# A change to a kernel

A Trainium2 kernel in Tile for eight cores. Each change is traced through the code before it is run; then its result is given, and at the end why.

## The inputs

From the reference program:

~~~python
kernel_name = 'mk_vit_tower_d1_tok_img1024_r4_658b71'
~~~

The reference program's inputs, by name, type and shape, before any split over the cores:

~~~text
x: bfloat16 [32, 3, 64, 64]
L0_tok_W: bfloat16 [256, 768]
L0_tok_b: bfloat16 [256]
L0_attn_w_q: bfloat16 [256, 1024]
L0_attn_w_k: bfloat16 [256, 1024]
L0_attn_w_v: bfloat16 [256, 1024]
L0_attn_w_u: bfloat16 [1024, 256]
L0_attn_b_u: bfloat16 [256]
L0_ffn_router_weight: bfloat16 [32, 256]
L0_ffn_e_score_bias: bfloat16 [32]
L0_ffn_gate_up_proj: bfloat16 [32, 256, 256]
L0_ffn_down_proj: bfloat16 [32, 256, 128]
L0_ffn_shared_gate_w: bfloat16 [256, 256]
L0_ffn_shared_up_w: bfloat16 [256, 256]
L0_ffn_shared_down_w: bfloat16 [256, 256]
~~~

## The kernel

This version passes the check below.

~~~python
import concourse.bass as bass
from concourse import mybir
BF = mybir.dt.bfloat16
FH = mybir.dt.float16
F32 = mybir.dt.float32
I32 = mybir.dt.int32
ALU = mybir.AluOpType
ACT = mybir.ActivationFunctionType
AX = mybir.AxisListType
ENG = mybir.EngineType
GROUPS = [list(range(8))]
LN64 = 4.1588830833596715
def input_shard_spec():
    c = ("core_a", "core_b", "hbm")
    return {
        "x": (c, None, None, None),
        "L0_ffn_gate_up_proj": (c, None, None),
        "L0_ffn_down_proj": (c, None, None),
    }
def kernel(tc, ins, outs):
    nc = tc.nc
    out = outs[0]
    vcopy, scopy = nc.vector.tensor_copy, nc.scalar.copy
    with (
        tc.sbuf_pool(name="sb", bufs=1) as sb,
        tc.psum_pool(name="ps", bufs=6) as psp,
        tc.psum_pool(name="fp", bufs=1) as fpp,
        tc.psum_pool(name="wp", bufs=1) as wpp,
        tc.manual_schedule(engines={ENG.PE, ENG.Activation, ENG.DVE, ENG.SP, ENG.Pool}),
    ):
        def tile(shape, dt, name):
            return sb.tile(shape, dt, name=name)
        def ps(shape, dt=F32):
            return psp.tile(shape, dt, name="mm", tag="mm")
        def tp(shape, dt=BF):
            return psp.tile(shape, dt, name="tps", tag="mm")
        x_sb = tile([48, 4, 256], BF, "x_sb")
        nc.sync.dma_start(out=x_sb[:], in_=ins["x"][:, :, :, :].rearrange("b c (n r) w -> (c n) b (r w)", r=4))
        w_sb = tile([128, 2, 768], BF, "w_sb")
        wsrc = ins["L0_tok_W"][:, :].rearrange("(j p) f -> p j f", p=128)
        nc.scalar.dma_start(out=w_sb[:, 0], in_=wsrc[:, 0])
        nc.sync.dma_start(out=w_sb[:, 1], in_=wsrc[:, 1])
        b_sb = tile([1, 256], BF, "b_sb")
        nc.scalar.dma_start(out=b_sb[:], in_=ins["L0_tok_b"][:].unsqueeze(0))
        bu_sb = tile([1, 256], BF, "bu_sb")
        nc.scalar.dma_start(out=bu_sb[:], in_=ins["L0_attn_b_u"][:].unsqueeze(0))
        wqkv = {n: tile([128, 2, 1024], BF, "w" + n) for n in ("q", "k", "v")}
        wu = tile([128, 8, 256], BF, "wu")
        def load_w(n):
            nc.sync.dma_start(out=wqkv[n][:], in_=ins["L0_attn_w_" + n][:, :].rearrange("(j p) f -> p j f", p=128))
        load_w("q")
        load_w("k")
        nc.sync.dma_start(out=wu[:], in_=ins["L0_attn_w_u"][:, :].rearrange("(j p) f -> p j f", p=128))
        load_w("v")
        gu = tile([128, 8, 256], BF, "gu")
        nc.sync.dma_start(out=gu[:], in_=ins["L0_ffn_gate_up_proj"][:, :, :].rearrange("e (j p) h -> p (e j) h", p=128))
        r_sb = tile([32, 256], BF, "r_sb")
        nc.sync.dma_start(out=r_sb[:], in_=ins["L0_ffn_router_weight"][:, :])
        sh = {}
        for n in ("gate", "up", "down"):
            t = tile([128, 2, 256], BF, "sh_" + n)
            nc.sync.dma_start(out=t[:], in_=ins[f"L0_ffn_shared_{n}_w"][:, :].rearrange("(j p) f -> p j f", p=128))
            sh[n] = t
        dn = tile([128, 8, 128], BF, "dn")
        nc.sync.dma_start(out=dn[:], in_=ins["L0_ffn_down_proj"][:, :, :].rearrange("e (j p) i -> p (e j) i", p=128))
        eb_sb = tile([64, 32], BF, "eb_sb")
        nc.sync.dma_start(out=eb_sb[:], in_=ins["L0_ffn_e_score_bias"][:].partition_broadcast(64))
        nc.scalar.preload_act_table_set("natural_log_exp_and_others")
        zt = tile([128, 256], BF, "zt")
        nc.vector.memset(zt[:], 0.0)
        wps = wpp.tile([128, 256], F32, name="wps")
        def warm(n):
            for _ in range(n):
                nc.tensor.matmul(wps[:, 0:128], lhsT=zt[:, 0:128], rhs=zt[:, 0:128], start=True, stop=True)
        warm(18)
        ident = tile([128, 128], BF, "ident")
        nc.gpsimd.memset(ident[:], 1.0)
        nc.gpsimd.affine_select(out=ident[:], in_=ident[:], compare_op=ALU.is_equal, fill=0.0, base=0,
                                pattern=[[-1, 128]], channel_multiplier=1)
        qi = tile([128, 16], I32, "qi")
        ki = tile([128, 16], I32, "ki")
        nc.gpsimd.iota(qi[:], pattern=[[0, 16]], base=0, channel_multiplier=1)
        nc.gpsimd.iota(ki[:], pattern=[[1, 16]], base=0, channel_multiplier=0)
        own = tile([128, 4, 64], BF, "own")
        nc.gpsimd.memset(own[:], 1.0)
        nc.gpsimd.affine_select(out=own[:], in_=own[:], compare_op=ALU.is_ge, fill=0.0, base=0,
                                pattern=[[128, 4], [-8, 64]], channel_multiplier=1)
        nc.gpsimd.affine_select(out=own[:], in_=own[:], compare_op=ALU.is_ge, fill=0.0, base=7,
                                pattern=[[-128, 4], [8, 64]], channel_multiplier=-1)
        pblk = tile([128, 8, 64], FH, "pblk")
        nc.gpsimd.memset(pblk[:], 0.0)
        onesh = tile([128, 128], FH, "onesh")
        nc.vector.memset(onesh[:], 1.0 / 256.0)
        onesb = tile([128, 128], BF, "onesb")
        nc.vector.memset(onesb[:], 1.0 / 256.0)
        eps = tile([128, 1], F32, "eps")
        nc.vector.memset(eps[:], 1e-5)
        ln64 = tile([128, 1], F32, "ln64")
        nc.vector.memset(ln64[:], -LN64)
        ones1 = tile([1, 64], BF, "ones1")
        nc.vector.memset(ones1[:], 1.0)
        qblk = tile([128, 8, 4, 2, 16], FH, "qblk")
        nc.vector.memset(qblk[:], 0.0)
        identh = tile([128, 128], FH, "identh")
        vcopy(identh[:], ident[:])
        nc.vector.tensor_single_scalar(qi[:], qi[:], 15, op=ALU.bitwise_and)
        mask = tile([128, 16], BF, "mask")
        nc.vector.tensor_tensor(out=mask[:], in0=ki[:], in1=qi[:], op=ALU.is_gt)
        nc.vector.tensor_scalar_mul(mask[:], mask[:], -1.0e30)
        pid = nc.vector.partition_id()
        selc = tile([32, 4], BF, "selc")
        vcopy(selc[:], ident[0:32, bass.ds(pid * 4, 4)])
        sel = tile([32, 4, 128], BF, "sel")
        vcopy(sel[:], selc[:].unsqueeze(2).to_broadcast([32, 4, 128]))
        xps = [tp([128, 4, 4, 48]) for _ in range(2)]
        for u in range(2):
            for r in range(4):
                for b in range(4):
                    nc.tensor.transpose(xps[u][u * 64:u * 64 + 64, b, r, :], x_sb[:, b, r * 64:r * 64 + 64], ident[0:48, 0:48])
        xT = tile([128, 6, 64], BF, "xT")
        for u in range(2):
            sl = slice(u * 64, u * 64 + 64)
            src = xps[u][sl].rearrange("p b (r o) (c n) -> p o r c b n", o=2, c=3)
            dst = xT[sl].rearrange("p (r k) (b n) -> p r k b n", r=2, b=4)
            for h in range(2):
                vcopy(dst[:, h, 2 - 2 * u], src[:, 1 - u, h, 1])
                vcopy(dst[:, h, u:u + 2], src[:, u, h, 0:3:2])
        wT = tile([128, 6, 256], BF, "wT")
        for j in range(2):
            for g in range(2):
                t = tp([128, 3, 128])
                for i in range(3):
                    c = g * 3 + i
                    nc.tensor.transpose(t[:, i, :], w_sb[:, j, c * 128:(c + 1) * 128], ident[:])
                (vcopy if (j, g) == (1, 0) else scopy)(wT[:, g * 3:g * 3 + 3, j * 128:(j + 1) * 128], t[:])
        fin = fpp.tile([64, 256], F32, name="fin")
        nc.tensor.matmul(fin[:], lhsT=ones1[:], rhs=b_sb[:], start=True, stop=False)
        def fin_patch(c0, c1):
            for c in range(c0, c1):
                nc.tensor.matmul(fin[:], lhsT=xT[:, c, :], rhs=wT[:, c, :], start=False, stop=False)
        hT = ps([128, 2, 64])
        for j in range(2):
            nc.tensor.matmul(hT[:, j, :], lhsT=b_sb[:, j * 128:(j + 1) * 128], rhs=ones1[:], start=True, stop=False)
            for c in range(6):
                nc.tensor.matmul(hT[:, j, :], lhsT=wT[:, c, j * 128:(j + 1) * 128], rhs=xT[:, c, :], start=False, stop=c == 5)
        fin_patch(0, 2)
        hT16 = tile([128, 2, 64], FH, "hT16")
        vcopy(hT16[:], hT[:])
        mn = ps([128, 64])
        for k in range(2):
            nc.tensor.matmul(mn[:], lhsT=onesh[:], rhs=hT16[:, k, :], start=k == 0, stop=k == 1)
        xc = tile([128, 2, 64], FH, "xc")
        nc.vector.tensor_tensor(out=xc[:], in0=hT16[:], in1=mn[:].unsqueeze(1).to_broadcast([128, 2, 64]), op=ALU.subtract)
        buc = tile([1, 256], FH, "buc")
        bum = tile([1, 1], F32, "bum")
        nc.vector.tensor_reduce(out=bum[:], in_=bu_sb[:], axis=AX.X, op=ALU.add)
        nc.vector.tensor_scalar_mul(bum[:], bum[:], 1.0 / 256.0)
        nc.vector.tensor_scalar(out=buc[:], in0=bu_sb[:], scalar1=bum[:], scalar2=None, op0=ALU.subtract)
        hT32 = tile([128, 2, 64], F32, "hT32")
        scopy(hT32[:], hT[:])
        sq = tile([128, 2, 64], BF, "sq")
        nc.vector.tensor_tensor(out=sq[:], in0=xc[:], in1=xc[:], op=ALU.mult)
        sqd = tile([128, 2, 4, 2, 16], BF, "sqd")
        xcb = xc[:].rearrange("p k (b q) -> p (k b) q", b=4).unsqueeze(2).to_broadcast([128, 8, 2, 16])
        nc.gpsimd.tensor_tensor(out=sqd[:].rearrange("p k b r q -> p (k b) r q"), in0=xcb, in1=xcb, op=ALU.mult)
        fin_patch(2, 4)
        kT = tile([128, 8, 64], FH, "kT")
        qk = {}
        def proj(n, g):
            dst = ps([128, 4, 64])
            for p in range(4):
                a = g * 4 + p
                for k in range(2):
                    nc.tensor.matmul(dst[:, p, :], lhsT=wqkv[n][:, k, a * 128:(a + 1) * 128], rhs=xc[:, k, :], start=k == 0, stop=k == 1)
            qk[n, g] = dst
        def qevac(g, par, eng):
            sl = slice(par * 64, par * 64 + 64)
            eng(qblk[sl, g * 4:(g + 1) * 4, :, par, :], qk["q", g][sl].rearrange("p a (b q) -> p a b q", b=4))
        proj("q", 0)
        var = ps([128, 64])
        for k in range(2):
            nc.tensor.matmul(var[:], lhsT=onesb[:], rhs=sq[:, k, :], start=k == 0, stop=k == 1)
        proj("q", 1)
        qevac(0, 0, vcopy)
        qevac(0, 1, vcopy)
        rs1 = tile([128, 64], F32, "rs1")
        nc.scalar.activation(out=rs1[:], in_=var[:], func=ACT.Ln, bias=eps[:])
        nc.scalar.activation(out=rs1[:], in_=rs1[:], func=ACT.Exp, scale=-0.5)
        qevac(1, 0, scopy)
        qevac(1, 1, scopy)
        proj("k", 0)
        proj("k", 1)
        for g in range(2):
            nc.vector.tensor_tensor(out=kT[:, g * 4:(g + 1) * 4], in0=qk["k", g][:],
                                    in1=rs1[:].unsqueeze(1).to_broadcast([128, 4, 64]), op=ALU.mult)
        n1 = tile([128, 2, 64], FH, "n1")
        nc.vector.tensor_tensor(out=n1[:], in0=xc[:], in1=rs1[:].unsqueeze(1).to_broadcast([128, 2, 64]), op=ALU.mult)
        sp = ps([128, 8, 16])
        nc.tensor.matmul(sp[:], lhsT=ident[:], rhs=mask[:].unsqueeze(1).to_broadcast([128, 8, 16]), start=True, stop=False)
        vd = ps([128, 1])
        for k in range(2):
            nc.tensor.matmul(vd[:], lhsT=sqd[:, k].rearrange("p b r q -> p (b r q)"), rhs=onesb[:, 0:1], start=k == 0, stop=k == 1)
        fin_patch(4, 6)
        rq = tile([128, 1], F32, "rq")
        nc.scalar.activation(out=rq[:], in_=vd[:], func=ACT.Ln, bias=eps[:])
        nc.scalar.activation(out=rq[:], in_=rq[:], func=ACT.Exp, scale=-0.5, bias=ln64[:])
        warm(2)
        for p in range(8):
            for b in range(4):
                nc.tensor.matmul(sp[32 * b:32 * b + 32, p, :], lhsT=qblk[:, p, b].rearrange("p r q -> p (r q)"),
                                 rhs=kT[:, p, b * 16:(b + 1) * 16], start=False, stop=p == 7)
            if p == 3:
                warm(2)
        wmh = tile([128, 8], FH, "wmh")
        half, w = wu[:, 4:8], 256
        while w > 1:
            w //= 2
            nxt = tile([128, 4, w], F32, f"wsum{w}")
            nc.gpsimd.tensor_tensor(out=nxt[:], in0=half[:, :, 0:w], in1=half[:, :, w:2 * w], op=ALU.add)
            half = nxt
        nc.gpsimd.tensor_scalar_mul(wmh[:, 4:8], half[:].rearrange("p a w -> p (a w)"), 1.0 / 256.0)
        wma = tile([128, 4], F32, "wma")
        wjunk = tile([128, 256], BF, "wjunk")
        def rowsum(p):
            nc.scalar.activation(out=wjunk[:], in_=wu[:, p, :], func=ACT.Copy, accum_out=wma[:, p:p + 1])
        v_sb = tile([64, 1024], FH, "v_sb")
        vps = []
        for hlf in range(2):
            vp = ps([64, 512])
            for k in range(2):
                nc.tensor.matmul(vp[:], lhsT=n1[:, k, :], rhs=wqkv["v"][:, k, hlf * 512:(hlf + 1) * 512], start=k == 0, stop=k == 1)
            vps.append(vp)
        rowsum(0)
        rowsum(1)
        guT = tile([128, 2, 8, 128], BF, "guT")
        dnT = tile([128, 8, 128], BF, "dnT")
        shT = {n: tile([128, 2, 256], BF, "shT_" + n) for n in ("gate", "up", "down")}
        rT = tile([128, 2, 32], BF, "rT")
        def t_router(eng):
            t = tp([128, 2, 32])
            for k in range(2):
                nc.tensor.transpose(t[:, k, :], r_sb[:, k * 128:(k + 1) * 128], ident[0:32, 0:32])
            eng(rT[:], t[:])
        def t_gu(k, hf, eng):
            t = tp([128, 4, 128])
            for i in range(4):
                nc.tensor.transpose(t[:, i, :], gu[:, hf * 4 + i, k * 128:(k + 1) * 128], ident[:])
            eng(guT[:, k, hf * 4:(hf + 1) * 4], t[:])
        def t_dn(hf, eng):
            t = tp([128, 4, 128])
            for i in range(4):
                nc.tensor.transpose(t[:, i, :], dn[:, hf * 4 + i, :], ident[:])
            eng(dnT[:, hf * 4:(hf + 1) * 4], t[:])
        def t_sh(n, eng):
            t = tp([128, 2, 256])
            for k in range(2):
                for j in range(2):
                    nc.tensor.transpose(t[:, k, j * 128:(j + 1) * 128], sh[n][:, j, k * 128:(k + 1) * 128], ident[:])
            eng(shT[n][:], t[:])
        mx = tile([128, 8], F32, "mx")
        nc.vector.tensor_reduce(out=mx[:], in_=sp[:], axis=AX.X, op=ALU.max)
        sc = tile([128, 8, 16], F32, "sc")
        nc.vector.tensor_tensor(out=sc[:], in0=sp[:], in1=mx[:].unsqueeze(2).to_broadcast([128, 8, 16]), op=ALU.subtract)
        xc32 = tile([128, 2, 64], F32, "xc32")
        nc.vector.tensor_tensor(out=xc32[:], in0=hT32[:], in1=mn[:].unsqueeze(1).to_broadcast([128, 2, 64]), op=ALU.subtract)
        ex = tile([128, 8, 16], F32, "ex")
        nc.scalar.activation(out=ex[:], in_=sc[:], func=ACT.Exp, scale=rq[:])
        for hlf in range(2):
            scopy(v_sb[:, hlf * 512:(hlf + 1) * 512], vps[hlf][:])
        warm(14)
        sm = tile([128, 8], F32, "sm")
        nc.vector.tensor_reduce(out=sm[:], in_=ex[:], axis=AX.X, op=ALU.add)
        nc.vector.reciprocal(sm[:], sm[:])
        for b in (3, 0, 1, 2):
            s = slice(32 * b, 32 * b + 32)
            eng = nc.gpsimd if b == 3 else nc.vector
            eng.tensor_tensor(out=pblk[s, :, b * 16:(b + 1) * 16], in0=ex[s],
                              in1=sm[s].unsqueeze(2).to_broadcast([32, 8, 16]), op=ALU.mult)
        pT = tile([64, 8, 128], FH, "pT")
        for g, eng in ((0, vcopy), (1, scopy)):
            t = tp([64, 4, 128], FH)
            for p in range(4):
                nc.tensor.transpose(t[:, p, :], pblk[:, g * 4 + p, :], identh[:])
            eng(pT[:, g * 4:(g + 1) * 4], t[:])
        rowsum(2)
        rowsum(3)
        t_gu(0, 0, vcopy)
        warm(2)
        aT = tile([128, 8, 64], FH, "aT")
        for g, eng in ((0, vcopy), (1, scopy)):
            pv = ps([128, 4, 4, 2, 16])
            for p in range(4):
                a = g * 4 + p
                nc.tensor.matmul(pv[:, p].rearrange("p b r q -> p (b r q)"), lhsT=v_sb[:, a * 128:(a + 1) * 128], rhs=pT[:, a, :], start=True, stop=True)
            for par in range(2):
                s = slice(par * 64, par * 64 + 64)
                eng(aT[s, g * 4:(g + 1) * 4, :].rearrange("p a (b q) -> p a b q", b=4), pv[s, :, :, par, :])
        nc.vector.tensor_scalar_mul(wmh[:, 0:4], wma[:], 1.0 / 256.0)
        t_gu(1, 0, scopy)
        t_router(vcopy)
        t_gu(0, 1, scopy)
        mo = ps([128, 64])
        for p in range(8):
            nc.tensor.matmul(mo[:], lhsT=wmh[:, p:p + 1].to_broadcast([128, 128]), rhs=aT[:, p, :], start=p == 0, stop=p == 7)
        xm = tile([128, 2, 64], F32, "xm")
        nc.vector.tensor_tensor(out=xm[:], in0=xc32[:], in1=mo[:].unsqueeze(1).to_broadcast([128, 2, 64]), op=ALU.subtract)
        oT = ps([128, 2, 64])
        for j in range(2):
            nc.tensor.matmul(oT[:, j, :], lhsT=buc[:, j * 128:(j + 1) * 128], rhs=ones1[:], start=True, stop=False)
            for p in range(8):
                nc.tensor.matmul(oT[:, j, :], lhsT=wu[:, p, j * 128:(j + 1) * 128], rhs=aT[:, p, :], start=False, stop=p == 7)
        h1c = tile([128, 2, 64], F32, "h1c")
        nc.vector.tensor_tensor(out=h1c[:], in0=oT[:], in1=xm[:], op=ALU.add)
        sq2 = tile([128, 2, 64], BF, "sq2")
        nc.vector.tensor_tensor(out=sq2[:], in0=h1c[:], in1=h1c[:], op=ALU.mult)
        nc.tensor.matmul(fin[:], lhsT=ones1[:], rhs=bu_sb[:], start=False, stop=False)
        def fin_attn(p0, p1):
            for p in range(p0, p1):
                nc.tensor.matmul(fin[:], lhsT=aT[:, p, :], rhs=wu[:, p, :], start=False, stop=False)
        fin_attn(0, 3)
        var2 = ps([128, 64])
        for k in range(2):
            nc.tensor.matmul(var2[:], lhsT=onesb[:], rhs=sq2[:, k, :], start=k == 0, stop=k == 1)
        t_sh("gate", vcopy)
        t_gu(1, 1, vcopy)
        fin_attn(3, 6)
        rs2 = tile([128, 64], F32, "rs2")
        nc.scalar.activation(out=rs2[:], in_=var2[:], func=ACT.Ln, bias=eps[:])
        nc.scalar.activation(out=rs2[:], in_=rs2[:], func=ACT.Exp, scale=-0.5)
        n2 = tile([128, 2, 64], FH, "n2")
        nc.vector.tensor_tensor(out=n2[:], in0=h1c[:], in1=rs2[:].unsqueeze(1).to_broadcast([128, 2, 64]), op=ALU.mult)
        every = tile([128, 8, 128], FH, "every")
        comb_all = tile([32, 8, 64], BF, "comb_all")
        with tc.collective(replica_groups=GROUPS, shared_outs=[every[:]], sems=1) as cc:
            (r0,) = cc.sems
            i0 = cc.remote_dma_broadcast_einops(every[:], n2[:].rearrange("p k t -> p (k t)"), remote_sem=r0, repeat="R p f -> S p R f")
            cc.wait_inc(r0, i0, acquire=[every[:]])
        lp = ps([64, 32])
        for k in range(2):
            nc.tensor.matmul(lp[:], lhsT=n2[:, k, :], rhs=rT[:, k, :], start=k == 0, stop=k == 1)
        nmx = tile([64, 1], F32, "nmx")
        nc.vector.tensor_reduce(out=nmx[:], in_=lp[:], axis=AX.X, op=ALU.max, negate=True)
        re = tile([64, 32], F32, "re")
        rsum = tile([64, 1], F32, "rsum")
        nc.scalar.activation(out=re[:], in_=lp[:], func=ACT.Exp, bias=nmx[:], accum_out=rsum[:])
        nc.scalar.preload_act_table_set("silu_and_others")
        fin_attn(6, 8)
        t_sh("up", vcopy)
        warm(6)
        rrec = tile([64, 1], F32, "rrec")
        nc.vector.reciprocal(rrec[:], rsum[:])
        corr = tile([64, 32], F32, "corr")
        nc.vector.scalar_tensor_tensor(out=corr[:], in0=re[:], scalar=rrec[:], in1=eb_sb[:], op0=ALU.mult, op1=ALU.add)
        top = tile([64, 8], F32, "top")
        nc.vector.max(out=top[:], in_=corr[:])
        nc.vector.memset(top[:, 6:8], 3.0e38)
        repl = tile([64, 32], F32, "repl")
        nc.vector.match_replace(out=repl[:], in_to_replace=top[:], in_values=corr[:], imm_value=-3.0e38)
        num = tile([64, 32], F32, "num")
        ssum = tile([64, 1], F32, "ssum")
        nc.vector.scalar_tensor_tensor(out=num[:], in0=repl[:], scalar=-3.0e38, in1=re[:], op0=ALU.is_le, op1=ALU.mult, accum_out=ssum[:])
        den = tile([64, 1], F32, "den")
        nc.vector.tensor_scalar(out=den[:], in0=ssum[:], scalar1=rrec[:], scalar2=1e-12, op0=ALU.mult, op1=ALU.max)
        nc.vector.reciprocal(den[:], den[:])
        comb = tile([64, 32], BF, "comb")
        nc.vector.tensor_scalar(out=comb[:], in0=num[:], scalar1=rrec[:], scalar2=den[:], op0=ALU.mult, op1=ALU.mult)
        ev = every[:].rearrange("p r (k t) -> p k t r", k=2)
        cv = comb_all[:].rearrange("e r t -> e t r")
        def gate_up(e):
            res = []
            for j in range(2):
                dst = ps([128, 512])
                for k in range(2):
                    nc.tensor.matmul(dst[:].rearrange("p (t r) -> p t r", r=8), lhsT=guT[:, k, 2 * e + j, :], rhs=ev[:, k], start=k == 0, stop=k == 1)
                res.append(dst)
            return res
        def act_mul(e, gup):
            sg = tile([128, 512], BF, f"sg{e}")
            nc.scalar.activation(out=sg[:], in_=gup[0][:], func=ACT.Silu)
            t1 = tile([128, 512], BF, f"t1{e}")
            nc.vector.tensor_tensor(out=t1[:], in0=sg[:], in1=gup[1][:], op=ALU.mult)
            return t1
        def weight(e):
            wb = ps([128, 512])
            nc.tensor.matmul(wb[:].rearrange("p (t r) -> p t r", r=8), lhsT=sel[:, e, :], rhs=cv, start=True, stop=True)
            ws = tile([128, 512], BF, f"ws{e}")
            scopy(ws[:], wb[:])
            return ws
        def weigh(e, t1, ws):
            hm = tile([128, 512], BF, f"hm{e}")
            nc.vector.tensor_tensor(out=hm[:], in0=t1[:], in1=ws[:], op=ALU.mult)
            return hm
        def down(e, hm):
            for c in range(4):
                nc.tensor.matmul(d[c // 2][:, c % 2, :], lhsT=hm[:, c * 128:(c + 1) * 128],
                                 rhs=dnT[:, 2 * e:2 * e + 2, :].rearrange("p j h -> p (j h)"), start=e == 0 and c % 2 == 0, stop=e == 3 and c % 2 == 1)
        gup0 = gate_up(0)
        ct = tp([32, 64])
        nc.tensor.transpose(ct[:], comb[:], ident[0:64, 0:64])
        cT = tile([32, 64], BF, "cT")
        vcopy(cT[:], ct[:])
        with tc.collective(replica_groups=GROUPS, shared_outs=[comb_all[:]], sems=1) as cc:
            (r1,) = cc.sems
            i1 = cc.remote_dma_broadcast_einops(comb_all[:], cT[:], remote_sem=r1, repeat="R p f -> S p R f")
            cc.wait_inc(r1, i1, acquire=[comb_all[:]])
        t10 = act_mul(0, gup0)
        gup1 = gate_up(1)
        t11 = act_mul(1, gup1)
        sgu = ps([128, 4, 64])
        for h, w in ((0, shT["gate"]), (1, shT["up"])):
            for j in range(2):
                for k in range(2):
                    nc.tensor.matmul(sgu[:, 2 * h + j, :], lhsT=w[:, k, j * 128:(j + 1) * 128], rhs=n2[:, k, :], start=k == 0, stop=k == 1)
        t_dn(0, scopy)
        ssg = tile([128, 2, 64], F32, "ssg")
        nc.scalar.activation(out=ssg[:], in_=sgu[:, 0:2], func=ACT.Silu)
        shm = tile([128, 2, 64], BF, "shm")
        nc.vector.tensor_tensor(out=shm[:], in0=ssg[:], in1=sgu[:, 2:4], op=ALU.mult)
        gup2 = gate_up(2)
        t_dn(1, scopy)
        w0 = weight(0)
        hm0 = weigh(0, t10, w0)
        t12 = act_mul(2, gup2)
        w1 = weight(1)
        hm1 = weigh(1, t11, w1)
        gup3 = gate_up(3)
        t13 = act_mul(3, gup3)
        w2 = weight(2)
        hm2 = weigh(2, t12, w2)
        d = [ps([128, 2, 256]) for _ in range(2)]
        down(0, hm0)
        down(1, hm1)
        w3 = weight(3)
        hm3 = weigh(3, t13, w3)
        t_sh("down", scopy)
        for j in range(2):
            nc.tensor.matmul(fin[:], lhsT=shm[:, j, :], rhs=shT["down"][:, j, :], start=False, stop=False)
        down(2, hm2)
        down(3, hm3)
        part = tile([128, 4, 256], BF, "part")
        scopy(part[:, 0:2, :], d[0][:])
        vcopy(part[:, 2:4, :], d[1][:])
        recv = tile([128, 4, 256], BF, "recv")
        with tc.collective(replica_groups=GROUPS, shared_outs=[recv[:]], sems=1) as cc:
            (r2,) = cc.sems
            i2 = cc.remote_dma_broadcast_einops(recv[:], part[:], remote_sem=r2, rearrange="R (t S) c h -> S (t R) c h")
            cc.wait_inc(r2, i2, acquire=[recv[:]])
        warm(8)
        for c in range(4):
            nc.tensor.matmul(fin[:], lhsT=own[:, c, :], rhs=recv[:, c, :], start=False, stop=c == 3)
        mine = tile([64, 256], BF, "mine")
        vcopy(mine[:], fin[:])
        fin_all = tile([64, 8, 256], BF, "fin_all")
        with tc.collective(replica_groups=GROUPS, shared_outs=[fin_all[:]], sems=1) as cc:
            (r3,) = cc.sems
            i3 = cc.remote_dma_broadcast_einops(fin_all[:], mine[:], remote_sem=r3, repeat="R p f -> S p R f")
            cc.wait_inc(r3, i3, acquire=[fin_all[:]])
        nc.sync.dma_start(out=out[:, :, :].rearrange("(r b) n h -> (b n) r h", r=8), in_=fin_all[:])
~~~

## The check

Each version is built for the chip and then run in the instruction-level simulator with its race detector on. The run must end, and the outputs must be finite and agree with the reference within bounds. A version can fail by a data race, a semaphore race, a deadlock, NaN or inf, wrong values, a read of memory that it has not written, or a refusal by the build. The simulator fills memory that was never written with NaN and refuses most reads of bytes that still belong to an earlier tile. Tile gives a tile its slot at its first write; tiles of one tag take their slots in the order in which the code first writes them, while other ready work may be reordered; a deadlock over slots is found when the kernel is built.

## Change 1, to the kernel above

~~~diff
--- before.py
+++ after.py
@@ -107,24 +107,21 @@
         mask = tile([128, 16], BF, "mask")
         nc.vector.tensor_tensor(out=mask[:], in0=ki[:], in1=qi[:], op=ALU.is_gt)
         nc.vector.tensor_scalar_mul(mask[:], mask[:], -1.0e30)
-        pid = nc.vector.partition_id()
-        selc = tile([32, 4], BF, "selc")
-        vcopy(selc[:], ident[0:32, bass.ds(pid * 4, 4)])
-        sel = tile([32, 4, 128], BF, "sel")
-        vcopy(sel[:], selc[:].unsqueeze(2).to_broadcast([32, 4, 128]))
-        xps = [tp([128, 4, 4, 48]) for _ in range(2)]
-        for u in range(2):
-            for r in range(4):
-                for b in range(4):
-                    nc.tensor.transpose(xps[u][u * 64:u * 64 + 64, b, r, :], x_sb[:, b, r * 64:r * 64 + 64], ident[0:48, 0:48])
+        xp = tp([128, 4, 2, 48])
+        for r in range(2):
+            for b in range(4):
+                nc.tensor.transpose(xp[:, b, r, :], x_sb[:, b, r * 128:r * 128 + 128], ident[0:48, 0:48])
+        warm(5)
         xT = tile([128, 6, 64], BF, "xT")
-        for u in range(2):
-            sl = slice(u * 64, u * 64 + 64)
-            src = xps[u][sl].rearrange("p b (r o) (c n) -> p o r c b n", o=2, c=3)
-            dst = xT[sl].rearrange("p (r k) (b n) -> p r k b n", r=2, b=4)
-            for h in range(2):
-                vcopy(dst[:, h, 2 - 2 * u], src[:, 1 - u, h, 1])
-                vcopy(dst[:, h, u:u + 2], src[:, u, h, 0:3:2])
+        for o in range(2):
+            src = xp[o * 64:o * 64 + 64].rearrange("p b r (c n) -> p r c b n", c=3)
+            for u in (o, 1 - o):
+                dst = xT[u * 64:u * 64 + 64].rearrange("p (r k) (b n) -> p r k b n", r=2, b=4)
+                for h in range(2):
+                    if u == o:
+                        vcopy(dst[:, h, o:o + 2], src[:, h, 0:3:2])
+                    else:
+                        vcopy(dst[:, h, 2 * o], src[:, h, 1])
         wT = tile([128, 6, 256], BF, "wT")
         for j in range(2):
             for g in range(2):
@@ -133,8 +130,12 @@
                     c = g * 3 + i
                     nc.tensor.transpose(t[:, i, :], w_sb[:, j, c * 128:(c + 1) * 128], ident[:])
                 (vcopy if (j, g) == (1, 0) else scopy)(wT[:, g * 3:g * 3 + 3, j * 128:(j + 1) * 128], t[:])
+        pid = nc.vector.partition_id()
+        selc = tile([32, 4], BF, "selc")
+        vcopy(selc[:], ident[0:32, bass.ds(pid * 4, 4)])
+        sel = tile([32, 4, 128], BF, "sel")
+        vcopy(sel[:], selc[:].unsqueeze(2).to_broadcast([32, 4, 128]))
         fin = fpp.tile([64, 256], F32, name="fin")
-        nc.tensor.matmul(fin[:], lhsT=ones1[:], rhs=b_sb[:], start=True, stop=False)
         def fin_patch(c0, c1):
             for c in range(c0, c1):
                 nc.tensor.matmul(fin[:], lhsT=xT[:, c, :], rhs=wT[:, c, :], start=False, stop=False)
@@ -143,19 +144,16 @@
             nc.tensor.matmul(hT[:, j, :], lhsT=b_sb[:, j * 128:(j + 1) * 128], rhs=ones1[:], start=True, stop=False)
             for c in range(6):
                 nc.tensor.matmul(hT[:, j, :], lhsT=wT[:, c, j * 128:(j + 1) * 128], rhs=xT[:, c, :], start=False, stop=c == 5)
-        fin_patch(0, 2)
+        warm(2)
         hT16 = tile([128, 2, 64], FH, "hT16")
         vcopy(hT16[:], hT[:])
         mn = ps([128, 64])
         for k in range(2):
             nc.tensor.matmul(mn[:], lhsT=onesh[:], rhs=hT16[:, k, :], start=k == 0, stop=k == 1)
+        nc.tensor.matmul(fin[:], lhsT=ones1[:], rhs=b_sb[:], start=True, stop=False)
+        fin_patch(0, 2)
         xc = tile([128, 2, 64], FH, "xc")
         nc.vector.tensor_tensor(out=xc[:], in0=hT16[:], in1=mn[:].unsqueeze(1).to_broadcast([128, 2, 64]), op=ALU.subtract)
-        buc = tile([1, 256], FH, "buc")
-        bum = tile([1, 1], F32, "bum")
-        nc.vector.tensor_reduce(out=bum[:], in_=bu_sb[:], axis=AX.X, op=ALU.add)
-        nc.vector.tensor_scalar_mul(bum[:], bum[:], 1.0 / 256.0)
-        nc.vector.tensor_scalar(out=buc[:], in0=bu_sb[:], scalar1=bum[:], scalar2=None, op0=ALU.subtract)
         hT32 = tile([128, 2, 64], F32, "hT32")
         scopy(hT32[:], hT[:])
         sq = tile([128, 2, 64], BF, "sq")
@@ -163,7 +161,6 @@
         sqd = tile([128, 2, 4, 2, 16], BF, "sqd")
         xcb = xc[:].rearrange("p k (b q) -> p (k b) q", b=4).unsqueeze(2).to_broadcast([128, 8, 2, 16])
         nc.gpsimd.tensor_tensor(out=sqd[:].rearrange("p k b r q -> p (k b) r q"), in0=xcb, in1=xcb, op=ALU.mult)
-        fin_patch(2, 4)
         kT = tile([128, 8, 64], FH, "kT")
         qk = {}
         def proj(n, g):
@@ -181,6 +178,7 @@
         for k in range(2):
             nc.tensor.matmul(var[:], lhsT=onesb[:], rhs=sq[:, k, :], start=k == 0, stop=k == 1)
         proj("q", 1)
+        fin_patch(2, 4)
         qevac(0, 0, vcopy)
         qevac(0, 1, vcopy)
         rs1 = tile([128, 64], F32, "rs1")
@@ -201,6 +199,7 @@
         for k in range(2):
             nc.tensor.matmul(vd[:], lhsT=sqd[:, k].rearrange("p b r q -> p (b r q)"), rhs=onesb[:, 0:1], start=k == 0, stop=k == 1)
         fin_patch(4, 6)
+        warm(5)
         rq = tile([128, 1], F32, "rq")
         nc.scalar.activation(out=rq[:], in_=vd[:], func=ACT.Ln, bias=eps[:])
         nc.scalar.activation(out=rq[:], in_=rq[:], func=ACT.Exp, scale=-0.5, bias=ln64[:])
@@ -213,13 +212,12 @@
                 warm(2)
         wmh = tile([128, 8], FH, "wmh")
         half, w = wu[:, 4:8], 256
-        while w > 1:
+        while w > 32:
             w //= 2
             nxt = tile([128, 4, w], F32, f"wsum{w}")
             nc.gpsimd.tensor_tensor(out=nxt[:], in0=half[:, :, 0:w], in1=half[:, :, w:2 * w], op=ALU.add)
             half = nxt
-        nc.gpsimd.tensor_scalar_mul(wmh[:, 4:8], half[:].rearrange("p a w -> p (a w)"), 1.0 / 256.0)
-        wma = tile([128, 4], F32, "wma")
+        wma = tile([128, 8], F32, "wma")
         wjunk = tile([128, 256], BF, "wjunk")
         def rowsum(p):
             nc.scalar.activation(out=wjunk[:], in_=wu[:, p, :], func=ACT.Copy, accum_out=wma[:, p:p + 1])
@@ -232,6 +230,10 @@
             vps.append(vp)
         rowsum(0)
         rowsum(1)
+        bum = tile([1, 1], F32, "bum")
+        buc = tile([1, 256], FH, "buc")
+        nc.scalar.activation(out=buc[:], in_=bu_sb[:], func=ACT.Copy, scale=-1.0 / 256.0, accum_out=bum[:])
+        nc.scalar.activation(out=buc[:], in_=bu_sb[:], func=ACT.Identity, bias=bum[:])
         guT = tile([128, 2, 8, 128], BF, "guT")
         dnT = tile([128, 8, 128], BF, "dnT")
         shT = {n: tile([128, 2, 256], BF, "shT_" + n) for n in ("gate", "up", "down")}
@@ -267,7 +269,7 @@
         nc.scalar.activation(out=ex[:], in_=sc[:], func=ACT.Exp, scale=rq[:])
         for hlf in range(2):
             scopy(v_sb[:, hlf * 512:(hlf + 1) * 512], vps[hlf][:])
-        warm(14)
+        warm(10)
         sm = tile([128, 8], F32, "sm")
         nc.vector.tensor_reduce(out=sm[:], in_=ex[:], axis=AX.X, op=ALU.add)
         nc.vector.reciprocal(sm[:], sm[:])
@@ -285,6 +287,8 @@
         rowsum(2)
         rowsum(3)
         t_gu(0, 0, vcopy)
+        nc.vector.tensor_reduce(out=wma[:, 4:8], in_=half[:], axis=AX.X, op=ALU.add)
+        nc.vector.tensor_scalar_mul(wmh[:], wma[:], 1.0 / 256.0)
         warm(2)
         aT = tile([128, 8, 64], FH, "aT")
         for g, eng in ((0, vcopy), (1, scopy)):
@@ -295,7 +299,6 @@
             for par in range(2):
                 s = slice(par * 64, par * 64 + 64)
                 eng(aT[s, g * 4:(g + 1) * 4, :].rearrange("p a (b q) -> p a b q", b=4), pv[s, :, :, par, :])
-        nc.vector.tensor_scalar_mul(wmh[:, 0:4], wma[:], 1.0 / 256.0)
         t_gu(1, 0, scopy)
         t_router(vcopy)
         t_gu(0, 1, scopy)
@@ -309,6 +312,7 @@
             nc.tensor.matmul(oT[:, j, :], lhsT=buc[:, j * 128:(j + 1) * 128], rhs=ones1[:], start=True, stop=False)
             for p in range(8):
                 nc.tensor.matmul(oT[:, j, :], lhsT=wu[:, p, j * 128:(j + 1) * 128], rhs=aT[:, p, :], start=False, stop=p == 7)
+        t_gu(1, 1, scopy)
         h1c = tile([128, 2, 64], F32, "h1c")
         nc.vector.tensor_tensor(out=h1c[:], in0=oT[:], in1=xm[:], op=ALU.add)
         sq2 = tile([128, 2, 64], BF, "sq2")
@@ -317,18 +321,20 @@
         def fin_attn(p0, p1):
             for p in range(p0, p1):
                 nc.tensor.matmul(fin[:], lhsT=aT[:, p, :], rhs=wu[:, p, :], start=False, stop=False)
-        fin_attn(0, 3)
+        fin_attn(0, 2)
         var2 = ps([128, 64])
         for k in range(2):
             nc.tensor.matmul(var2[:], lhsT=onesb[:], rhs=sq2[:, k, :], start=k == 0, stop=k == 1)
         t_sh("gate", vcopy)
-        t_gu(1, 1, vcopy)
-        fin_attn(3, 6)
+        t_dn(0, scopy)
+        fin_attn(2, 5)
         rs2 = tile([128, 64], F32, "rs2")
         nc.scalar.activation(out=rs2[:], in_=var2[:], func=ACT.Ln, bias=eps[:])
         nc.scalar.activation(out=rs2[:], in_=rs2[:], func=ACT.Exp, scale=-0.5)
         n2 = tile([128, 2, 64], FH, "n2")
         nc.vector.tensor_tensor(out=n2[:], in0=h1c[:], in1=rs2[:].unsqueeze(1).to_broadcast([128, 2, 64]), op=ALU.mult)
+        t_dn(1, scopy)
+        t_sh("up", scopy)
         every = tile([128, 8, 128], FH, "every")
         comb_all = tile([32, 8, 64], BF, "comb_all")
         with tc.collective(replica_groups=GROUPS, shared_outs=[every[:]], sems=1) as cc:
@@ -344,13 +350,10 @@
         rsum = tile([64, 1], F32, "rsum")
         nc.scalar.activation(out=re[:], in_=lp[:], func=ACT.Exp, bias=nmx[:], accum_out=rsum[:])
         nc.scalar.preload_act_table_set("silu_and_others")
-        fin_attn(6, 8)
-        t_sh("up", vcopy)
-        warm(6)
-        rrec = tile([64, 1], F32, "rrec")
-        nc.vector.reciprocal(rrec[:], rsum[:])
+        fin_attn(5, 8)
+        warm(12)
         corr = tile([64, 32], F32, "corr")
-        nc.vector.scalar_tensor_tensor(out=corr[:], in0=re[:], scalar=rrec[:], in1=eb_sb[:], op0=ALU.mult, op1=ALU.add)
+        nc.vector.scalar_tensor_tensor(out=corr[:], in0=eb_sb[:], scalar=rsum[:], in1=re[:], op0=ALU.mult, op1=ALU.add)
         top = tile([64, 8], F32, "top")
         nc.vector.max(out=top[:], in_=corr[:])
         nc.vector.memset(top[:, 6:8], 3.0e38)
@@ -360,10 +363,10 @@
         ssum = tile([64, 1], F32, "ssum")
         nc.vector.scalar_tensor_tensor(out=num[:], in0=repl[:], scalar=-3.0e38, in1=re[:], op0=ALU.is_le, op1=ALU.mult, accum_out=ssum[:])
         den = tile([64, 1], F32, "den")
-        nc.vector.tensor_scalar(out=den[:], in0=ssum[:], scalar1=rrec[:], scalar2=1e-12, op0=ALU.mult, op1=ALU.max)
+        nc.vector.tensor_scalar(out=den[:], in0=rsum[:], scalar1=1e-12, scalar2=ssum[:], op0=ALU.mult, op1=ALU.max)
+        comb = tile([64, 32], BF, "comb")
         nc.vector.reciprocal(den[:], den[:])
-        comb = tile([64, 32], BF, "comb")
-        nc.vector.tensor_scalar(out=comb[:], in0=num[:], scalar1=rrec[:], scalar2=den[:], op0=ALU.mult, op1=ALU.mult)
+        nc.vector.tensor_scalar_mul(comb[:], num[:], den[:])
         ev = every[:].rearrange("p r (k t) -> p k t r", k=2)
         cv = comb_all[:].rearrange("e r t -> e t r")
         def gate_up(e):
@@ -395,6 +398,7 @@
                 nc.tensor.matmul(d[c // 2][:, c % 2, :], lhsT=hm[:, c * 128:(c + 1) * 128],
                                  rhs=dnT[:, 2 * e:2 * e + 2, :].rearrange("p j h -> p (j h)"), start=e == 0 and c % 2 == 0, stop=e == 3 and c % 2 == 1)
         gup0 = gate_up(0)
+        gup1 = gate_up(1)
         ct = tp([32, 64])
         nc.tensor.transpose(ct[:], comb[:], ident[0:64, 0:64])
         cT = tile([32, 64], BF, "cT")
@@ -404,23 +408,20 @@
             i1 = cc.remote_dma_broadcast_einops(comb_all[:], cT[:], remote_sem=r1, repeat="R p f -> S p R f")
             cc.wait_inc(r1, i1, acquire=[comb_all[:]])
         t10 = act_mul(0, gup0)
-        gup1 = gate_up(1)
         t11 = act_mul(1, gup1)
         sgu = ps([128, 4, 64])
         for h, w in ((0, shT["gate"]), (1, shT["up"])):
             for j in range(2):
                 for k in range(2):
                     nc.tensor.matmul(sgu[:, 2 * h + j, :], lhsT=w[:, k, j * 128:(j + 1) * 128], rhs=n2[:, k, :], start=k == 0, stop=k == 1)
-        t_dn(0, scopy)
+        gup2 = gate_up(2)
         ssg = tile([128, 2, 64], F32, "ssg")
         nc.scalar.activation(out=ssg[:], in_=sgu[:, 0:2], func=ACT.Silu)
         shm = tile([128, 2, 64], BF, "shm")
         nc.vector.tensor_tensor(out=shm[:], in0=ssg[:], in1=sgu[:, 2:4], op=ALU.mult)
-        gup2 = gate_up(2)
-        t_dn(1, scopy)
         w0 = weight(0)
+        t12 = act_mul(2, gup2)
         hm0 = weigh(0, t10, w0)
-        t12 = act_mul(2, gup2)
         w1 = weight(1)
         hm1 = weigh(1, t11, w1)
         gup3 = gate_up(3)
@@ -429,27 +430,28 @@
         hm2 = weigh(2, t12, w2)
         d = [ps([128, 2, 256]) for _ in range(2)]
         down(0, hm0)
-        down(1, hm1)
         w3 = weight(3)
         hm3 = weigh(3, t13, w3)
+        down(1, hm1)
         t_sh("down", scopy)
+        down(2, hm2)
         for j in range(2):
             nc.tensor.matmul(fin[:], lhsT=shm[:, j, :], rhs=shT["down"][:, j, :], start=False, stop=False)
-        down(2, hm2)
         down(3, hm3)
         part = tile([128, 4, 256], BF, "part")
-        scopy(part[:, 0:2, :], d[0][:])
-        vcopy(part[:, 2:4, :], d[1][:])
+        vcopy(part[:, 0:2, :], d[0][:])
+        scopy(part[:, 2:4, :], d[1][:])
         recv = tile([128, 4, 256], BF, "recv")
         with tc.collective(replica_groups=GROUPS, shared_outs=[recv[:]], sems=1) as cc:
             (r2,) = cc.sems
             i2 = cc.remote_dma_broadcast_einops(recv[:], part[:], remote_sem=r2, rearrange="R (t S) c h -> S (t R) c h")
             cc.wait_inc(r2, i2, acquire=[recv[:]])
-        warm(8)
+        warm(10)
         for c in range(4):
             nc.tensor.matmul(fin[:], lhsT=own[:, c, :], rhs=recv[:, c, :], start=False, stop=c == 3)
         mine = tile([64, 256], BF, "mine")
-        vcopy(mine[:], fin[:])
+        vcopy(mine[:, 0:128], fin[:, 0:128])
+        vcopy(mine[:, 128:256], fin[:, 128:256])
         fin_all = tile([64, 8, 256], BF, "fin_all")
         with tc.collective(replica_groups=GROUPS, shared_outs=[fin_all[:]], sems=1) as cc:
             (r3,) = cc.sems
~~~

### Trace

Step 1, the diff in order.
- `xp` (one "mm" tile, [128,4,2,48] BF) replaces two `xps` tiles; eight transposes replace 32. The `xT` copies are rewritten and `warm(5)` is added.
- `pid`, `selc`, `sel` move below the `wT` evacuations.
- The `fin` start matmul and `fin_patch(0, 2)` move after `mn`; `fin_patch(2, 4)` moves after `proj("q", 1)`; warms are added on bank `wps`.
- `buc`/`bum` move from DVE to two ACT instructions after `rowsum(1)`.
- The Pool tree stops at width 32. `wma` becomes [128,8], with a DVE reduce into columns 4:8 and one scale into `wmh`.
- `t_gu(1, 1)`, `t_dn(0)`, `t_dn(1)`, `t_sh("up")` move earlier and use `scopy`; `fin_attn` splits as 0:2, 2:5, 5:8.
- Router: `rrec` is removed; `corr`, `den`, `comb` are rewritten.
- Experts: `gate_up(1)` goes before `ct`; `gate_up(2)`, `act_mul(2)`, `down(1)`, `down(2)` are reordered.
- `part` swaps engines; `mine` is copied in two halves.

Step 2, the patch layout. Does `xT` hold the same values? The old code put row index 2h+o of `x_sb`, channel c, at 64-wide block 2k+u of group h. For u=0: k=0 took (o=0,c=0), k=1 took (0,2), k=2 took (1,1). For u=1: k=0 took (0,1), k=1 took (1,0), k=2 took (1,2).
In the new code, `x_sb[:, b, r * 128:r * 128 + 128]` puts o on partitions o*64. First trip, o=0,u=0: `dst[:, h, 0:2] = src[:, h, 0:3:2]` gives k=0,1 from c=0,2 at o=0. Next, o=0,u=1: `dst[:, h, 0]` takes c=1. Then o=1,u=1: `dst[:, h, 1:3]` takes c=0,2 at o=1. Last, o=1,u=0: `dst[:, h, 2]` takes c=1. All twelve 64-row blocks over h=0,1 match and every `xT` chunk is written.

Step 3, legality of those copies. The output of each transpose is [128,48] bf16 at byte (2b+r)*96, a multiple of 4 with an even count, so the Trainium skill's page on PSUM has each element land at its own address. The last one ends at 768 bytes, inside one bank. Input [48,128] against `ident[0:48, 0:48]` has matching contraction.
The cross cases read partitions 64..127 of PSUM and write 0..63 of `xT`, or the reverse. Is a shift between input and output allowed? The VectorE page keeps input quadrant and output quadrant as separate states and warns only of two SBUF inputs in different quadrants; here there is one PSUM input. It does not state the permission outright. Starts of 0 and 64 with 64 partitions fit the quadrants, so nothing printed forbids it, and some doubt stays with this access.

Step 4, `fin`. Is the start still first? `nc.tensor.matmul(fin[:], lhsT=ones1[:], rhs=b_sb[:], start=True` now directly precedes `fin_patch(0, 2)`. Chunks 2:4 and 4:6 follow, then `fin_attn` 0:2, 2:5, 5:8, each p once. `shm` and `own` finish the group. `fin` owns its bank through pool "fp", and the warms write only `wps`, so no other start clears its bits.

Step 5, `buc`. The first ACT instruction computes Copy with `scale=-1.0 / 256.0`, and `accum_out=bum[:]` adds the fp32 results: -mean. The second, Identity with `bias=bum[:]`, gives bu - mean, as before, overwriting the scratch in `buc`. Is `bum` read stale? It is a tile dependency, for which Tile makes the wait. The output is FH and the accumulator F32. The ScalarE page lists copy and identity in every set. The reader, `lhsT=buc[...]` in `oT`, comes later.

Step 6, row sums. w runs 128, 64, 32; at w=32 the loop ends with `half` [128,4,32] F32. The reduce over X gives [128,4], into `wma[:, 4:8]`. Columns 0..3 come from `rowsum(0)` to `rowsum(3)`, all coded above `tensor_scalar_mul(wmh[:], wma[:], ...)`. Eight columns are written before the eight are read, and `mo` reads `wmh` afterwards.

Step 7, router arithmetic. New `corr` = eb*rsum + re, the old one times rsum, which is positive; the top six stay in order up to rounding. `den` = max(rsum*1e-12, ssum), and `comb` = num/den. The old value was num/rsum divided by max(ssum/rsum, 1e-12), the same number. One pointer scalar `ssum` beside an immediate is allowed by the scalar operand rules. No line still names `rrec`. `rsum` is written by the Exp activation above.

Step 8, slots of "mm", six of them. Could a first write wait on a later reader?
- At `proj("q", 1)`: `mn`, q0, `var`, q1 are live, four (`hT` ends at `hT32`).
- At `vp`: `mn`, `sp`, two `vp`, four.
- `t_gu(1, 1, scopy)` beside `oT`: two.
- `t_sh("gate")` and `t_dn(0)` beside `var2`: at most three, and `var2` ends at the Ln coded below.
- At `ct`: two of `gup0`, two of `gup1`, `ct`: five. `vcopy(cT[:], ct[:])` follows with no wait on the gups.
- At `gup2`: `sgu` plus two, three; then `w0` beside `gup2` (after `shm`), three.
- At the end: `d` two, `w3`, `t_sh("down")`, four.
At none of these points is a seventh slot needed, so program order satisfies all of them.

Step 9, does the earlier `gate_up(1)` hold up the second collective? It waits for `every`, exactly what `gate_up(0)` before it already awaits, and its weights are `guT` chunks 2 and 3 from `t_gu(0, 0)` and `t_gu(1, 0)`. `gate_up(2)` uses chunks 4 and 5, whose copies `t_gu(0, 1)` and `t_gu(1, 1)` are above. No cross-core cycle appears: `comb` needs only local `lp`.

Step 10, tail. `down` runs e=0,1,2,3; the start on c=0 and c=2 comes at e=0 only, each `d` tile filling its own 2 KiB bank. `dnT` comes from `t_dn(0)` and `t_dn(1)`, above. `shT["up"]` is written before `sgu`. The `part` halves come from different banks on different engines. The two `mine` copies cover 0:128 and 128:256, both before the broadcast. `sel` is still written well before `weight(0)`.

Step 11, weighing. Values, accumulation groups and slots all close. The riskiest new access is the partition-shifting copy `vcopy(dst[:, h, 2 * o], src[:, h, 1])`; its values are closed by the mapping of step 2, and its legality rests on aligned starts at 0 and 64 with a single PSUM input. The forecast is that the version will pass, with a refusal of an operand form as the main remaining risk.

Verdict before the run: it passes the check (chance of passing: 86 in 100).

### Result

The version passed the check.

## Why change 1 passed

A near version read memory that it had not written, or went out of bounds:

~~~text
concourse.bass_interp.WorkerFailure: Worker process crashed during simulation: 1 (exit code 1), 2 (exit code 1), 3 (exit code 1), 4 (exit code 1), 5 (exit code 1), 6 (exit code 1), 7 (exit code 1), 8 (exit code 1)
Worker 1 raised RuntimeError: Attempt to read data for sbuf tensor xT_206 (id: 35) accessed memory that's partially uninitialized
(The other workers' errors are in this exception's `raised`, and on stderr.)
~~~

From that version to this one:

~~~diff
--- before.py
+++ after.py
@@ -122,5 +122,5 @@
                         vcopy(dst[:, h, o:o + 2], src[:, h, 0:3:2])
                     else:
-                        vcopy(dst[:, h, 2 * u], src[:, h, 1])
+                        vcopy(dst[:, h, 2 * o], src[:, h, 1])
         wT = tile([128, 6, 256], BF, "wT")
         for j in range(2):
@@ -273,9 +273,10 @@
         sm = tile([128, 8], F32, "sm")
         nc.vector.tensor_reduce(out=sm[:], in_=ex[:], axis=AX.X, op=ALU.add)
+        nc.vector.reciprocal(sm[:], sm[:])
         for b in (3, 0, 1, 2):
             s = slice(32 * b, 32 * b + 32)
-            eng = nc.vector
+            eng = nc.gpsimd if b == 3 else nc.vector
             eng.tensor_tensor(out=pblk[s, :, b * 16:(b + 1) * 16], in0=ex[s],
-                              in1=sm[s].unsqueeze(2).to_broadcast([32, 8, 16]), op=ALU.divide)
+                              in1=sm[s].unsqueeze(2).to_broadcast([32, 8, 16]), op=ALU.mult)
         pT = tile([64, 8, 128], FH, "pT")
         for g, eng in ((0, vcopy), (1, scopy)):
@@ -365,5 +366,6 @@
         nc.vector.tensor_scalar(out=den[:], in0=rsum[:], scalar1=1e-12, scalar2=ssum[:], op0=ALU.mult, op1=ALU.max)
         comb = tile([64, 32], BF, "comb")
-        nc.vector.tensor_scalar(out=comb[:], in0=num[:], scalar1=den[:], scalar2=None, op0=ALU.divide)
+        nc.vector.reciprocal(den[:], den[:])
+        nc.vector.tensor_scalar_mul(comb[:], num[:], den[:])
         ev = every[:].rearrange("p r (k t) -> p k t r", k=2)
         cv = comb_all[:].rearrange("e r t -> e t r")
~~~

The place most easily broken is the rewritten fill of `xT`. The code decides it: the eight copies must cover every partition half of all six chunks before a matmul reads them.

With `dst[:, h, 2 * o]` the cross copies complement the pair copies. Lower half (u=0): o=0 writes k=0,1 and o=1 writes k=2. Upper half (u=1): o=1 writes k=1,2 and o=0 writes k=0. Over h=0,1 that is twelve 64-partition blocks, each written once, with the source row and channel of the old code.

The near version has `dst[:, h, 2 * u]`. There the lower half's cross copy goes to k=0, over an earlier write, and the upper half's goes to k=2. Chunks 2 and 5 stay unwritten on partitions 0..63, chunks 0 and 3 on 64..127. The message names a partially uninitialized read of `xT_206`; the reader is likely the first `hT` matmul on `rhs=xT[:, c, :]` with c=0, which takes all 128 partitions.

The other reworked reads have their writers too: `wma` columns 0:4 from `rowsum` and 4:8 from the reduce, all coded before `wmh`.

The trace in hindsight. Step 2 decided it: it listed k for each pair of o and u and found all twelve blocks, exactly what the near version lacks. No step that the verdict rests on proved false. The doubt in step 3 about copies whose input and output start on different partitions is settled for the build and simulator only, which accepted them; a chip run is not run. Slot counts in step 8 recount to at most five of six, at `ct`; its last count of four is one too high, since `weight(3)` copies its PSUM tile out before `t_sh("down")` is coded, which leaves three.

To carry over. When a copy loop that fills a tile is re-indexed, list the destination block for every trip in each partition half and confirm that each is written; an index in the wrong loop variable can overwrite one block and leave another empty.
